# Cross-attention between two half-step, top-one-routed expert FFNs with layer norms

A Trainium2 kernel in raw Bass, and a series of changes to it. Each change is traced through the code, then its result is given.

The kernel routes each row to one of `E` experts, adds half of that expert's FFN output, runs cross-attention against `context`, and then routes and applies the experts a second time. SP issues the loads, Pool gathers and sorts rows and issues accumulating DMAs, ACT normalises and writes the high parts, DVE writes low parts and biases, and PE does the matmuls and transposes. Operands of the expert and attention matmuls are held as a high and a low `f32r` part, and their product is the sum of three partial products. For w1, ACT copies `WRAW` into `W1H` and its negative into `W1L` and counts `w1_split`; Pool DMAs then add w1 back onto `W1L` and count `w1_lo`. An expert's part of `WRAW` is reused for w2 once `w1_split` has counted that expert. Counted semaphores order all engines and the reuse of bytes between the `prep`, `ffn` and `att` buffer groups.

## The inputs

The reference program's inputs, by name, type and shape:

~~~text
L0_attn_x: float32 [16, 256, 128]
L0_attn_context: float32 [2, 256, 96]
L0_attn_Wq: float32 [128, 1024]
L0_attn_Wk: float32 [96, 1024]
L0_attn_Wv: float32 [96, 1024]
L0_attn_Wout: float32 [1024, 128]
L0_attn_bout: float32 [128]
L0_ffn_gate_w: float32 [8, 128]
L0_ffn_gate_b: float32 [8]
L0_ffn_expert_bias: float32 [8]
L0_ffn_w1: float32 [8, 128, 512]
L0_ffn_b1: float32 [8, 512]
L0_ffn_w2: float32 [8, 512, 128]
L0_ffn_b2: float32 [8, 128]
~~~

## The kernel

This version passes the check below. Parts that the changes do not touch are left out, as marked.

~~~python
import concourse.bass as bass
from concourse import mybir
from contextlib import ExitStack
P = 128
EPS = 1e-05
def macaron_kernel(nc, x, context, Wq, Wk, Wv, Wout, bout, gate_w, gate_b, expert_bias, w1, b1, w2, b2, out):
    fp32, f32r, i32, bf16, fp16 = (mybir.dt.float32, mybir.dt.float32r, mybir.dt.int32, mybir.dt.bfloat16,
                                   mybir.dt.float16)
    ALU = mybir.AluOpType
    ACT = mybir.ActivationFunctionType
    AX = mybir.AxisListType
    ds = bass.ds
    N = x.shape[0] * x.shape[1]
    D = x.shape[2]
    T = N // P
    KEYS = context.shape[0] * context.shape[1]
    KC = KEYS // P
    C = context.shape[2]
    H = Wq.shape[1] // D
    SCALE = float(D) ** -0.5
    SHARPEN = 1.5
    E, F = w1.shape[0], w1.shape[2]
    FC = F // P
    SLOTS = T + E - 1
    G = 4
    NG = T // G
    CH = 8
    NCH = T // CH
    HALF = T // 2
    ROW = D + 3
    SHIFT, RSTD, ID = D, D + 1, D + 2
    R = 12
    x_rows = x.rearrange("b n d -> (b n) d").rearrange("(p t) d -> p t d", t=T)
    out_rows = out.rearrange("b n d -> (b n) d")
    xs = nc.dram_tensor("x_stats", [N, ROW], fp32, kind="Internal").ap()
    xs_rows = xs.rearrange("(p t) w -> p t w", t=T)
    x1 = nc.dram_tensor("x1_packed", [N + P, ROW], fp32, kind="Internal").ap()
    REGION = T + 1
    EMPTY = SLOTS - T
    slots = nc.dram_tensor("slots", [(E * REGION + EMPTY) * P, ROW], fp32, kind="Internal").ap()
    slot_tiles = slots.rearrange("(j p) w -> p j w", p=P)
    ctx = ExitStack()
    with ctx:
        def sb(name, shape, dt, where=ctx):
            return where.enter_context(nc.sbuf_tensor(name, shape, dt))
        def sem(name):
            return ctx.enter_context(nc.semaphore(name))
        ROWS = sb("rows", [P, T, ROW], fp32)
        W1H = sb("w1_hi", [P, E, F], f32r)
        W1L = sb("w1_lo", [P, E, F], f32r)
        W2HL = sb("w2_hi_lo", [P, E, FC, 2, D], f32r)
        MH = sb("m_hi", [P, H, KEYS], f32r)
        ML = sb("m_lo", [P, H, KEYS], f32r)
        VWH = sb("vw_hi", [P, H, KC, D], f32r)
        VWL = sb("vw_lo", [P, H, KC, D], f32r)
        XN = sb("xn", [P, G, D], fp32)
        XNT = sb("xnT_or_oT", [P, G * P], fp32)
        XS = sb("slot_rows", [P, R, ROW], fp32)
        IDN = sb("ident", [P, P], fp32)
        BEFORE = sb("before", [P, P], bf16)
        ONES = sb("ones", [P, P], bf16)
        FILL = sb("fill", [P, ROW], fp32)
        NHALF = sb("nhalf", [P, CH], fp32)
        GWT = sb("gate_wT", [P, E], fp32)
        GBEB = sb("gate_b_expert_b", [P, E], fp32)
        BO = sb("bout", [P, 1], fp32)
        PREF = sb("pref", [P, E], fp32)
        TIDX = sb("tile_index", [P, SLOTS], fp32)
        BN = [sb(f"bn{k}", [P, G, 6], fp32) for k in range(2)]
        MV = sb("mean_var", [P, G, 2], fp32)
        VE = sb("var_eps", [P, G], fp32)
        RS = sb("rstd", [P, G], fp32)
        SH = sb("shift", [P, G], fp32)
        LG = sb("logits", [P, G, E], fp32)
        MX = sb("row_max", [P, G], fp32)
        OH = [sb(f"onehot{k}", [P, E, 1 + G], bf16) for k in range(2)]
        BASE = sb("region_base", [P, E, G], bf16)
        BASER = sb("region_row", [P, E], fp32)
        WRK = sb("route_work", [P, E, G], fp32)
        POSF = sb("pos_f", [P, G], fp32)
        POS = [sb(f"pos{k}", [P, G], i32) for k in range(2)]
        CNT = sb("counts", [P, 4, E], fp32)
        CNTI = sb("counts_int", [P, 2, E], i32)
        TAIL = sb("region_tail", [P, E], i32)
        ET = sb("expert_of_tile", [P, SLOTS], i32)
        TB = sb("block_of_tile", [P, SLOTS], i32)
        ISLOT = sb("row_of_slot", [P, SLOTS], i32)
        DOFF = sb("packed_row_of_tile", [P, SLOTS], i32)
        ETF = sb("tile_f", [P, SLOTS], fp32)
        SEL = sb("sel", [P, SLOTS, E], fp32)
        ONF = sb("ones_f", [P, 1], fp32)
        NM = sb("neg_max", [P, 4], fp32)
        SU = sb("row_sum", [P, 4], fp32)
        RI = sb("row_inv", [P, 4], fp32)
        with ExitStack() as prep:
            WQR = sb("wq", [P, H, D], fp32, prep)
            WKR = sb("wk", [C, H, D], fp32, prep)
            WVR = sb("wv", [C, H, D], fp32, prep)
            WOR = sb("wout", [P, H, D], fp32, prep)
            CTX = sb("ctx", [P, KC, C], fp32, prep)
            CTXT = sb("ctxT", [C, KEYS], fp32, prep)
            CM = sb("ctx_mean", [C, 2], fp32, prep)
            CTXK = sb("ctxT_sharp", [C, KEYS], fp32, prep)
            WT = sb("wqT_wkT_wvT", [P, P + 2 * C], fp32, prep)
            WW = sb("wk_wqT_and_wv_wout", [C, 2, D], fp32, prep)
            GWR = sb("gate_w", [E, D], fp32, prep)
            GM = sb("gate_w_mean", [E, 2], fp32, prep)
            GB = sb("gate_b", [P, E], fp32, prep)
            EB = sb("expert_bias", [P, E], fp32, prep)
            BN0 = sb("bn_first", [P, CH, 6], fp32, prep)
            OHA = sb("onehot_first", [P, T, E], bf16, prep)
            SUMS = sb("onehot_sums", [P, 2, E], bf16, prep)
# ... lines 113 to 115 left out
            RANK = sb("rank", [P, HALF], fp32, prep)
            RNI = sb("rank_int", [P, 2, HALF], i32, prep)
            LOF = sb("rank_low", [P, T], fp32, prep)
            HIF = sb("rank_high_rows", [P, T], fp32, prep)
            SWT = sb("start_by_tile", [P, T, E], fp32, prep)
            SIDX = sb("slot_of_row", [P, T], fp32, prep)
            IOT = sb("iota_h", [P, P], fp16, prep)
            VAL = sb("row_code", [P, T], fp32, prep)
            OHLX = sb("onehot_low_rest", [P, CH, P], fp16, prep)
            ISF = sb("row_of_slot_f", [P, 3, SLOTS], fp32, prep)
            WRAW = sb("w_raw", [P, E, F], fp32, prep)
        with ExitStack() as ffn:
            B1 = sb("b1", [P, E, F], fp32, ffn)
            B2 = sb("b2", [P, E, D], fp32, ffn)
            XSN = sb("slot_xn", [P, 2, D], fp32, ffn)
            XTH = sb("slot_xT_hi", [P, 2, P], f32r, ffn)
            XTL = sb("slot_xT_lo", [P, 2, P], f32r, ffn)
            HB = sb("h", [P, 3, F], fp32, ffn)
            HTH = sb("hT_hi", [P, 2, FC * P], f32r, ffn)
            HTL = sb("hT_lo", [P, 2, FC * P], f32r, ffn)
            YT = sb("y_lo_half", [P, 2, D], fp32, ffn)
        with ExitStack() as att:
            AXH = sb("xT_hi", [P, 2, G * P], f32r, att)
            AXL = sb("xT_lo", [P, 2, G * P], f32r, att)
            PR = sb("probs", [P, 4, KEYS], fp32, att)
            PTH = sb("probsT_hi", [P, 2, KC, G * P], f32r, att)
            PTL = sb("probsT_lo", [P, 2, KC, G * P], f32r, att)
        XTC = [XN[:, :, :].rearrange("p g d -> p (g d)"), XNT[:, :]]
        OHS = [a.bitcast(fp16)[:, 0:CH * SLOTS].rearrange("p (t j) -> p t j", t=CH) for a in XTC]
        OHL = [XS[:, :, :].rearrange("p r w -> p (r w)").bitcast(fp16)[:, c * CH * P:(c + 1) * CH * P]
               .rearrange("p (t q) -> p t q", t=CH) for c in range(NCH - 1)] + [OHLX[:, :, :]]
        BK = [ctx.enter_context(nc.psum_tensor(f"bank{i}", [P, 512], fp32)) for i in range(8)]
        x_in = [sem(f"x_in{k}") for k in range(NCH)]
        small_in, bout_in, ctx_in = sem("small_in"), sem("bout_in"), sem("ctx_in")
        attw_in = [sem(f"attw_in{k}") for k in range(2)]
        w_in = [sem(f"w1_then_w2_in{e}") for e in range(E)]
        xs_out = sem("x_stats_out")
        memsets, consts_ready, fill_ready = sem("memsets"), sem("consts_ready"), sem("fill_ready")
        gw_step, gate_ps, gate_ready = sem("gate_bias_and_weights"), sem("gate_ps"), sem("gate_ready")
        w1_split, w1_lo, w2_split, w2_lo = sem("w1_split"), sem("w1_lo_summed"), sem("w2_split"), sem("w2_lo_summed")
        ctxT_ps, ctxT_ready, ctx_mean, ctxK_ready = (sem("ctxT_ps"), sem("ctxT_ready"), sem("ctx_mean_ready"),
                                                    sem("ctxT_sharp_ready"))
        wT_ps, wT_ready, ww_ps, ww_ready = sem("wT_ps"), sem("wT_ready"), sem("ww_ps"), sem("ww_ready")
        m_ps, vw_ps = sem("m_ps"), sem("vw_ps")
        m_hi, m_lo = sem("m_hi"), sem("m_lo")
        vw_hi, vw_lo = sem("vw_hi"), sem("vw_lo")
        pool_passed, dve_passed = sem("pool_passed"), sem("dve_passed")
        x_bn, x_agg, x_ve, x_rstd, x_shift = (sem("x_bn"), sem("x_mean_var"), sem("x_var_eps"), sem("x_rstd"),
                                              sem("x_shift"))
        x_T, xT_kept, x_logits = sem("x_T"), sem("xT_kept"), sem("x_logits")
        pick_step, picked, sums_ready = sem("pick_step"), sem("picked"), sem("sums_ready")
# ... lines 167 to 201 left out
        HG = H * G
        UNITS = NG * HG
        LAG_T, LAG_AV = 3, 8
        XT_BANK, LOGIT_BANK, WT_BANK, WW_BANK = [0, 1], [2, 3], 4, 5
        M_BANK = [6, 6, 6, 1, 6, 1, 6, 1]
        VW_BANK = [7, 7, 7, 0, 7, 0, 7, 0]
        LOGITS, RANKS0, RANKS, TOTALS = 0, P, 0, 64
        TOTAL_BANK, PLACE_BANK, RANK_BANK = 2, 3, 7
        def rounds(slot):
            for n in range(UNITS + LAG_AV):
                slot(n)
        def unit(u):
            return 0 <= u < UNITS
        def after(n, s, back):
            g = n // HG - back
            return [g] if n % HG == s and 0 <= g < NG else []
        def ahead(n, s):
            return after(n, s, -1)
        def tiles(step, lags):
            for m in range(SLOTS + lags):
                step(m)
        CLOSE = SLOTS - 5
        def wait_rows(eng, r, j):
            if j >= CLOSE:
                eng.wait_ge(s_close, (SLOTS - CLOSE) * r + j - CLOSE + 1)
            else:
                eng.wait_ge(s_fin, CLOSE * r + j + 1)
        def live(m, lag):
            return 0 <= m - lag < SLOTS
        def users(k):
            return (SLOTS - 1 - k) // R + 1
        registers = [0]
        def register_of(eng, at, top):
            registers[0] += 1
            reg = eng.alloc_register(f"loaded{registers[0]}")
            eng.reg_load(reg, at)
            return eng.snap(reg, donate=True, min_val=0, max_val=top)
        def expert(eng, j):
            return register_of(eng, ET[0:1, j:j + 1], E - 1)
        def fill_tails(eng, experts_):
            eng.wait_ge(tail_ready, 1)
            for e in experts_:
                row = register_of(eng, TAIL[0:1, e:e + 1], E * REGION * P - P)
                eng.dma_start(slots[ds(row, P), :], FILL[:, :]).then_inc(tail_filled, 16)
        def apart(eng, passed):
            eng.sem_inc(passed, 1)
        def tiles_of_group(g):
            return range(G * g, G * g + G)
        @block.sync
        def _(sp):
            def load_x(c):
                sp.dma_start(ROWS[:, CH * c:CH * c + CH, 0:D], x_rows[:, CH * c:CH * c + CH, :]).then_inc(x_in[c], 16)
            def load_w1(e):
                sp.dma_start(WRAW[:, e, :], w1[e]).then_inc(w_in[e], 16)
            def load_w2(e):
                sp.wait_ge(w1_split, e + 1)
                sp.dma_start(WRAW[:, e, :].rearrange("p (c d) -> p c d", c=FC),
                             w2[e].rearrange("(c p) d -> p c d", p=P)).then_inc(w_in[e], 16)
            def load_biases(r):
                sp.dma_start(B1[:, :, :], b1.partition_broadcast(P)).then_inc(b1_in, 16)
                if r == 0:
                    sp.wait_ge(m_ps, H)
                    sp.wait_ge(vw_ps, H)
                sp.dma_start(B2[:, :, :], b2.partition_broadcast(P)).then_inc(b2_in, 16)
            def load_heads(k, names):
                hs = slice(H // 2 * k, H // 2 * (k + 1))
                if "q" in names:
# ... lines 269 to 296 left out
            def load_group(g):
                sp.dma_start(ROWS[:, G * g:G * g + G, :],
                             x1[G * P * g:G * P * (g + 1), :].rearrange("(p i) w -> p i w", i=G))\
                    .then_inc(x1_in[min(g, 1)], 16)
            def last_tile(g):
                return min(G * (g + 1) + E - 2, SLOTS - 1)
# ... lines 303 to 336 left out
        def _(pool):
# ... lines 338 to 358 left out
            def consts_of_second_routing():
                pool.iota(BASE[:, :, :], pattern=[[REGION, E], [0, G]], base=0, channel_multiplier=0,
                          allow_small_or_imprecise_dtypes=True)
                pool.iota(BASER[:, :], pattern=[[REGION * P, E]], base=0, channel_multiplier=0,
                          allow_small_or_imprecise_dtypes=True)
                pool.iota(TIDX[:, :], pattern=[[1, SLOTS]], base=0, channel_multiplier=0,
                          allow_small_or_imprecise_dtypes=True).then_inc(consts_ready, 1)
                pool.iota(FILL[:, ID:ID + 1].bitcast(i32), pattern=[[0, 1]], base=N, channel_multiplier=0)\
                    .then_inc(fill_ready, 1)
            for c in range(NCH):
                own = slice(CH * c, CH * c + CH)
                pool.wait_ge(x_ve, c + 1)
                apart(pool, pool_passed)
                pool.tensor_tensor(ROWS[:, own, RSTD], ROWS[:, own, RSTD], NHALF[:, :], ALU.pow).then_inc(x_rstd, 1)
                if c == 0:
                    consts_of_second_routing()
            def w1_low(k):
                pool.wait_ge(w1_split, 2 * k + 2)
                apart(pool, pool_passed)
                pool.dma_start(W1L[:, 2 * k:2 * k + 2, :], w1[2 * k:2 * k + 2].rearrange("e d f -> d e f"),
                               accum_op=ALU.add).then_inc(w1_lo, 16)
            def w2_low(k):
                pool.wait_ge(w2_split, 2 * k + 2)
                apart(pool, pool_passed)
                pool.dma_start(W2HL[:, 2 * k:2 * k + 2, :, 1, :],
                               w2[2 * k:2 * k + 2].rearrange("e (c p) d -> p e c d", p=P),
                               accum_op=ALU.add).then_inc(w2_lo, 16)
            for k in range(E // 2):
                w1_low(k)
            def gather(j):
                if j >= SLOTS:
                    return
                if j == 0:
                    pool.wait_ge(islot_ready, 1)
                    pool.wait_ge(xs_out, 16 * NCH)
                if j >= R:
                    pool.wait_ge(x1_out, 16 * (j - R + 1))
                apart(pool, pool_passed)
                pool.indirect_dma_start(XS[:, j % R, :], None, xs, bass.IndirectOffsetOnAxis(
                    ap=ISLOT[:, j:j + 1], axis=0), bounds_check=N - 1, oob_is_err=False)\
                    .then_inc(pool_moved[j % R], 16)
            def add_low(r, j):
                pool.wait_ge(s_yhi, SLOTS * r + j + 1)
                pool.wait_ge(s_ylo, SLOTS * r + j + 1)
                apart(pool, pool_passed)
                if j < CLOSE:
                    pool.tensor_tensor(XS[:, j % R, 0:D], XS[:, j % R, 0:D], YT[:, j % 2, :], ALU.add)\
                        .then_inc(s_fin, 1)
            def ln_power(job):
                pool.wait_ge(ln_ve, job + 1)
                apart(pool, pool_passed)
                pool.tensor_tensor(RS[:, :], VE[:, :], NHALF[:, 0:G], ALU.pow).then_inc(ln_rstd, 1)
            LEAD = 7
            for j in range(LEAD):
                gather(j)
                if 1 <= j <= E // 2:
                    w2_low(j - 1)
            for j in range(SLOTS):
                gather(j + LEAD)
                add_low(0, j)
                if j == CLOSE - 1:
                    ln_power(0)
            def x2_power(g):
                own = slice(G * g, G * g + G)
                pool.wait_ge(x2_ve, g + 1)
                apart(pool, pool_passed)
                pool.tensor_tensor(ROWS[:, own, RSTD], ROWS[:, own, RSTD], NHALF[:, 0:G], ALU.pow)\
                    .then_inc(x2_rstd, 1)
            def sort_tile(g, i):
                if i == 0:
                    pool.wait_ge(pos_ready, g + 1)
                    pool.wait_ge(x2_shift, g + 1)
                    apart(pool, pool_passed)
                pool.indirect_dma_start(slots, bass.IndirectOffsetOnAxis(ap=POS[g % 2][:, i:i + 1], axis=0),
                                        ROWS[:, G * g + i, :], None).then_inc(sorted_rows[g % 2], 16)
            def slot(n):
                if n and unit(n - 1):
                    u = n - 1
                    pool.wait_ge(row_inv, u + 1)
                    apart(pool, pool_passed)
                    pool.tensor_scalar(PR[:, u % 4, :], PR[:, u % 4, :], RI[:, u % 4:u % 4 + 1], 1.0,
                                       ALU.mult, ALU.mult).then_inc(normed, 1)
# ... lines 441 to 453 left out
            def step(m):
                if live(m, 5):
                    j = m - 5
                    add_low(1, j)
                    wait_rows(pool, 1, j)
                    apart(pool, pool_passed)
                    pool.indirect_dma_start(
                        out_rows, bass.IndirectOffsetOnAxis(ap=XS[:, j % R, ID:ID + 1].bitcast(i32), axis=0),
# ... lines 462 to 464 left out
        def _(act):
# ... lines 466 to 474 left out
            def xT_keep(q):
                act.wait_ge(x_T, q + 1)
                if q >= 2:
                    act.wait_ge(x_logits, q - 1)
                act.activation(XTC[q % 2], BK[XT_BANK[q % 2]][:, :], ACT.Copy).then_inc(xT_kept, 1)
            def wT_evac(h):
                act.wait_ge(wT_ps, h + 1)
                if h:
                    act.wait_ge(ww_ps, h)
                act.activation(WT[:, :], BK[WT_BANK][:, 0:P + 2 * C], ACT.Copy).then_inc(wT_ready, 1)
            def ww_evac(h):
                act.wait_ge(ww_ps, h + 1)
                if h:
                    act.wait_ge(m_ps, h)
                    act.wait_ge(vw_ps, h)
                act.activation(WW[:, :, :].rearrange("c s d -> c (s d)"), BK[WW_BANK][0:C, 0:2 * D], ACT.Copy)\
                    .then_inc(ww_ready, 1)
            def products(h):
                act.wait_ge(m_ps, h + 1)
                act.activation(MH[:, h, :], BK[M_BANK[h]][:, :], ACT.Copy).then_inc(m_hi, 1)
                act.wait_ge(vw_ps, h + 1)
                act.activation(VWH[:, h, :, :].rearrange("p c d -> p (c d)"), BK[VW_BANK[h]][:, :], ACT.Copy)\
                    .then_inc(vw_hi, 1)
            def w1_high(e):
                act.wait_ge(w_in[e], 16)
                act.activation(W1H[:, e, :], WRAW[:, e, :], ACT.Copy)
                act.activation(W1L[:, e, :], WRAW[:, e, :], ACT.Copy, scale=-1.0).then_inc(w1_split, 1)
            def w2_high(e):
                act.wait_ge(w_in[e], 32)
                raw = WRAW[:, e, :].rearrange("p (c d) -> p c d", c=FC)
                act.activation(W2HL[:, e, :, 0, :], raw, ACT.Copy)
                act.activation(W2HL[:, e, :, 1, :], raw, ACT.Copy, scale=-1.0).then_inc(w2_split, 1)
            act.wait_ge(consts_ready, 1)
            act.activation(SU[:, :], IDN[:, 0:4], ACT.Copy)
            xT_keep(0)
            xT_keep(1)
            act.wait_ge(ctxT_ps, 1)
            act.activation(CTXT[:, :], BK[M_BANK[0]][0:C, :], ACT.Copy, accum_out=CM[:, 0:1]).then_inc(ctxT_ready, 1)
            act.wait_ge(ctx_mean, 1)
            act.activation(CTXK[:, :], CTXT[:, :], ACT.Identity, bias=CM[:, 1:2], scale=SHARPEN * SCALE)\
                .then_inc(ctxK_ready, 1)
            wT_evac(0)
            ww_evac(0)
# ... lines 518 to 538 left out
            def ln_norm(job, tiles_):
# ... lines 540 to 542 left out
                for i in tiles_:
                    last = act.activation(XN[:, i, :], ROWS[:, G * job + i, 0:D], ACT.Identity, bias=SH[:, i:i + 1],
                                          scale=RS[:, i:i + 1])
                if i == G - 1:
                    last.then_inc(ln_xn, 1)
            def ln_keep(job, bank):
                act.wait_ge(ln_T, job + 1)
                act.activation(AXH[:, job % 2, :], BK[bank][:, :], ACT.Copy).then_inc(xT_hi, 1)
            def experts(r):
                def slot_norm(m):
                    act.wait_ge((slot_in if r else pool_moved)[m % R], 16 * (m // R + 1))
                    if m >= 2:
                        act.wait_ge(s_xT, SLOTS * r + m - 1)
                    act.activation(XSN[:, m % 2, :], XS[:, m % R, 0:D], ACT.Identity,
                                   bias=XS[:, m % R, SHIFT:SHIFT + 1], scale=XS[:, m % R, RSTD:RSTD + 1])\
                        .then_inc(s_xn, 1)
                def step(m):
                    if live(m, 5):
                        j = m - 5
                        act.wait_ge(s_y, SLOTS * r + j + 1)
                        if j >= 2:
                            wait_rows(act, r, j - 2)
                        act.activation(YT[:, j % 2, :], BK[6 + j % 2][:, D:2 * D], ACT.Copy, scale=0.5)\
                            .then_inc(s_ylo, 1)
                    if live(m, 3):
                        j = m - 3
                        act.wait_ge(s_hT, SLOTS * r + j + 1)
                        if j >= 2:
                            act.wait_ge(s_y, SLOTS * r + j - 1)
                        elif j == 0 and r == 0:
                            act.wait_ge(w2_split, 4)
                        act.activation(HTH[:, j % 2, :], BK[4 + j % 2][:, :], ACT.Relu).then_inc(s_hhi, 1)
                    if live(m, 0):
                        act.wait_ge(s_xT, SLOTS * r + m + 1)
                        if m >= 2:
                            act.wait_ge(s_h, SLOTS * r + m - 1)
                        act.activation(XTH[:, m % 2, :], BK[m % 2][:, 0:P], ACT.Copy).then_inc(s_xhi, 1)
                    if live(m, -1):
                        slot_norm(m + 1)
                    if r == 0 and m == SLOTS + 1:
                        ln_norm(0, range(G // 2, G))
                    if r == 0 and m == SLOTS + 3:
                        act.wait_ge(s_hb, SLOTS)
                        ln_keep(0, 1)
                if r == 1:
                    fill_tails(act, range(1, E, 2))
                slot_norm(0)
                tiles(step, 5)
            experts(0)
            def slot(n):
# ... lines 593 to 598 left out
                if unit(n - LAG_T):
                    u = n - LAG_T
                    act.wait_ge(pT_ps, u + 1)
                    if u == 0:
                        wait_rows(act, 0, SLOTS - 1)
                    if u % G == 0 and u // G >= 2:
                        act.wait_ge(av, G * (u // G) - G)
                    act.activation(PTH[:, (u // G) % 2, :, (u % G) * P:(u % G + 1) * P],
                                   BK[2 + u % 2][:, :].rearrange("p (c q) -> p c q", c=KC), ACT.Copy)\
                        .then_inc(pT_hi, 1)
                for i in range(G):
# ... lines 610 to 624 left out
            def x2T_evac(g):
                act.wait_ge(x2_T, g + 1)
                act.wait_ge(oT_ps, g + 1)
                act.activation(XNT[:, :], BK[7][:, :], ACT.Copy).then_inc(x2T_kept, 1)
            rounds(slot)
            o_evac(NG - 1)
# ... lines 631 to 633 left out
        def _(dve):
# ... lines 635 to 650 left out
            def shift_of(rows_):
                return v.scalar_tensor_tensor(out=ROWS[:, rows_, SHIFT], in0=ROWS[:, rows_, SHIFT], scalar=-1.0,
                                              in1=ROWS[:, rows_, RSTD], op0=ALU.mult, op1=ALU.mult)
            def x_shift_of(c):
                dve.wait_ge(x_rstd, c + 1)
                shift_of(slice(CH * c, CH * c + CH)).then_inc(x_shift, 1)
# ... lines 657 to 690 left out
            def split_ranks(hf):
# ... lines 692 to 704 left out
                dve.wait_ge(rank0_step, done + 5)
                v.tensor_tensor(HIF[:, own], RANK[:, :], LOF[:, own], ALU.subtract)
            def low_onehots(c):
                for i in range(CH):
                    t = CH * c + i
                    last = v.tensor_scalar(OHL[c][:, i, :], IOT[:, :], LOF[:, t:t + 1], None, ALU.is_equal)
                last.then_inc(low_ready, 1)
            def link(ins, step, count):
                count[0] += 1
                ins.then_inc(step, 1)
                dve.wait_ge(step, count[0])
# ... lines 716 to 725 left out
            def experts_of_tiles(r):
                step, count = table_step[r], table_count[r]
                link(v.tensor_tensor(SEL[:, :, :], per_tile(ends), TIDX[:, :].unsqueeze(2).to_broadcast([P, SLOTS, E]),
                                     ALU.is_le), step, count)
                link(v.tensor_reduce(ETF[:, :], SEL[:, :, :], AX.X, ALU.add), step, count)
                ins = v.tensor_scalar(ET[:, :], ETF[:, :], float(E - 1), None, ALU.min)
                if r == 0:
                    ins.then_inc(routed, 1)
                else:
                    link(ins, step, count)
            total0 = BK[TOTAL_BANK][:, 0:E]
            total1 = BK[RANK_BANK][:, TOTALS:TOTALS + E]
            def places():
                dve.wait_ge(total_ps, 1)
                count_tiles(0, total0)
                step, count = table_step[0], table_count[0]
                link(v.tensor_tensor(starts, ends, tiles_of, ALU.subtract), step, count)
                link(v.tensor_tensor(SWT[:, :, :], OHA[:, :, :], starts.unsqueeze(1).to_broadcast([P, T, E]), ALU.mult),
                     step, count)
# ... lines 745 to 765 left out
            def packed_rows():
                step, count = table_step[0], table_count[0]
                link(v.tensor_scalar(spare, tiles_of, float(P), None, ALU.mult), step, count)
                link(v.tensor_tensor(spare, spare, total0, ALU.subtract), step, count)
                link(v.tensor_tensor(SEL[:, :, :], SEL[:, :, :], per_tile(spare), ALU.mult), step, count)
                dve.wait_ge(routed, 1)
                link(v.tensor_reduce(ETF[:, :], SEL[:, :, :], AX.X, ALU.add), step, count)
                link(v.scalar_tensor_tensor(out=ETF[:, :], in0=TIDX[:, :], scalar=float(P), in1=ETF[:, :],
                                            op0=ALU.mult, op1=ALU.subtract), step, count)
                v.tensor_scalar(DOFF[:, :], ETF[:, :], float(N), None, ALU.min).then_inc(packed_ready, 1)
            def blocks_of_tiles():
                dve.wait_ge(total_ps, 2)
                v.tensor_tensor(TAIL[:, :], total1, BASER[:, :], ALU.add).then_inc(tail_ready, 1)
                count_tiles(1, total1)
                step, count = table_step[1], table_count[1]
                link(v.tensor_scalar(spare, tiles_of, -1.0, float(REGION), ALU.mult, ALU.add), step, count)
                experts_of_tiles(1)
                link(v.tensor_tensor(SEL[:, :, :], SEL[:, :, :], per_tile(spare), ALU.mult), step, count)
                link(v.tensor_reduce(ETF[:, :], SEL[:, :, :], AX.X, ALU.add), step, count)
                v.tensor_tensor(TB[:, :], ETF[:, :], TIDX[:, :], ALU.add).then_inc(routed, 1)
            def head(h):
                dve.wait_ge(m_hi, h + 1)
                v.tensor_tensor(ML[:, h, :], BK[M_BANK[h]][:, :], MH[:, h, :].bitcast(fp32), ALU.subtract)\
                    .then_inc(m_lo, 1)
                dve.wait_ge(vw_hi, h + 1)
                v.tensor_tensor(VWL[:, h, :, :].rearrange("p c d -> p (c d)"), BK[VW_BANK[h]][:, :],
                                VWH[:, h, :, :].rearrange("p c d -> p (c d)").bitcast(fp32), ALU.subtract)\
                    .then_inc(vw_lo, 1)
            gate_weights()
            x_stats(0)
            x_moments(0)
            dve.wait_ge(gate_ps, 1)
# ... lines 798 to 828 left out
            low_onehots(3)
            slot_onehots(0)
            slot_onehots(1)
            head(5)
            slot_onehots(2)
            slot_onehots(3)
            head(6)
            rows_of_slots()
            experts_of_tiles(0)
            head(7)
            packed_rows()
            def ln_stats(job, tiles_):
                for i in tiles_:
                    last = v.bn_stats(BN[0][:, i, :], ROWS[:, G * job + i, 0:D])
                if i == G - 1:
                    last.then_inc(ln_bn, 1)
            def ln_moments(job):
                dve.wait_ge(ln_bn, job + 1)
                if job:
                    dve.wait_ge(ln_xn, job)
                for i in range(G):
                    last = v.bn_aggr(MV[:, i, :], BN[0][:, i, :])
                last.then_inc(ln_agg, 1)
                dve.wait_ge(ln_agg, job + 1)
                v.tensor_scalar(VE[:, :], MV[:, :, 1], EPS, None, ALU.add).then_inc(ln_ve, 1)
            def ln_shift_of(job):
                dve.wait_ge(ln_rstd, job + 1)
                v.scalar_tensor_tensor(out=SH[:, :], in0=MV[:, :, 0], scalar=-1.0, in1=RS[:, :],
                                       op0=ALU.mult, op1=ALU.mult).then_inc(ln_shift, 1)
# ... lines 858 to 863 left out
            def xT_low(job, bank, cols):
                dve.wait_ge(xT_hi, job + 1)
                last = v.tensor_tensor(AXL[:, job % 2, cols], BK[bank][:, cols], AXH[:, job % 2, cols].bitcast(fp32),
                                       ALU.subtract)
                if cols.stop == G * P:
                    last.then_inc(xT_lo, 1)
            def experts(r):
                def step(m):
                    if m == 2:
                        dve.wait_ge(b2_in, 16 * (r + 1))
                        v.tensor_scalar(B2[:, :, :], B2[:, :, :], 0.5, None, ALU.mult).then_inc(bias_half, 1)
                        dve.wait_ge(bias_half, r + 1)
                        dve.wait_ge(b1_in, 16 * (r + 1))
                    if live(m, 2):
                        j = m - 2
                        e = expert(dve, j)
                        dve.wait_ge(s_h, SLOTS * r + j + 1)
                        if j >= 3:
                            dve.wait_ge(s_hT, SLOTS * r + j - 2)
                        v.tensor_tensor(HB[:, j % 3, :].unsqueeze(1), BK[2 + j % 2][:, :].unsqueeze(1),
                                        B1[:, ds(e, 1), :], ALU.add).then_inc(s_hb, 1)
                        row = XS[:, j % R, 0:D].unsqueeze(1)
                        v.tensor_tensor(row, row, B2[:, ds(e, 1), :], ALU.add).then_inc(s_xb, 1)
                    if live(m, 5):
                        j = m - 5
                        row = XS[:, j % R, 0:D]
                        dve.wait_ge(s_ylo, SLOTS * r + j + 1)
                        dve.wait_ge(s_xb, SLOTS * r + j + 1)
                        v.scalar_tensor_tensor(out=row, in0=BK[6 + j % 2][:, 0:D], scalar=0.5, in1=row,
                                               op0=ALU.mult, op1=ALU.add).then_inc(s_yhi, 1)
                        if j >= CLOSE:
                            dve.wait_ge(s_yhi, SLOTS * r + j + 1)
                            v.tensor_tensor(row, row, YT[:, j % 2, :], ALU.add).then_inc(s_close, 1)
                    if live(m, 3):
                        j = m - 3
                        dve.wait_ge(s_hhi, SLOTS * r + j + 1)
                        v.scalar_tensor_tensor(out=HTL[:, j % 2, :], in0=BK[4 + j % 2][:, :], scalar=0.0,
                                               in1=HTH[:, j % 2, :].bitcast(fp32), op0=ALU.max,
                                               op1=ALU.subtract).then_inc(s_hlo, 1)
                    if live(m, 0):
                        dve.wait_ge(s_xhi, SLOTS * r + m + 1)
                        v.tensor_tensor(XTL[:, m % 2, :], BK[m % 2][:, 0:P], XTH[:, m % 2, :].bitcast(fp32),
                                        ALU.subtract).then_inc(s_xlo, 1)
                    if r == 0 and m == SLOTS - 2:
                        dve.wait_ge(x1_in[0], 16)
                        ln_stats(0, range(G))
                        ln_moments(0)
                    if r == 0 and m == SLOTS + 1:
                        ln_shift_of(0)
                        ln_first()
                tiles(step, 5)
            experts(0)
            xT_low(0, 1, slice(0, G * P))
            def new_row(g, i):
                dve.wait_ge(oT_ps, g + 1)
                row = ROWS[:, G * g + i, 0:D]
                v.tensor_tensor(row, row, BK[7][:, i * D:(i + 1) * D], ALU.add).then_inc(x2_ready, 1)
            def x2_stats(g, i):
                dve.wait_ge(x2_ready, G * g + i + 1)
                last = v.bn_stats(BN[1][:, i, :], ROWS[:, G * g + i, 0:D])
                if i == G - 1:
                    last.then_inc(x2_bn, 1)
# ... lines 926 to 933 left out
            def x2_shift_of(g):
                dve.wait_ge(x2_rstd, g + 1)
                shift_of(slice(G * g, G * g + G)).then_inc(x2_shift, 1)
            CHAIN = 6
# ... lines 938 to 986 left out
            def slot(n):
# ... lines 988 to 991 left out
                if unit(n - LAG_T - 1):
# ... lines 993 to 995 left out
                    v.tensor_tensor(PTL[at], BK[2 + u % 2][:, :].rearrange("p (c q) -> p c q", c=KC),
                                    PTH[at].bitcast(fp32), ALU.subtract).then_inc(pT_lo, 1)
                if unit(n - 1):
                    u = n - 1
# ... lines 1000 to 1039 left out
        def _(pe):
# ... lines 1041 to 1076 left out
            def slot_rows(c):
                pe.wait_ge(low_ready, c + 1)
                pe.wait_ge(place_ready, c + 1)
                for i in range(CH):
                    t = CH * c + i
                    last = pe.matmul(BK[PLACE_BANK][:, 0:SLOTS], OHL[c][:, i, :], OHS[c % 2][:, i, :],
                                     start=(t == 0), stop=(t == T - 1))
                last.then_inc(place_ps, 1)
            def three(out_, wh, wl, mh, ml, start, stop):
                pe.matmul(out_, wh, mh, start=start, stop=False)
                pe.matmul(out_, wh, ml, start=False, stop=False)
                return pe.matmul(out_, wl, mh, start=False, stop=stop)
            def xn_transposes(job, bank):
                pe.wait_ge(ln_xn, job + 1)
                for i in range(G):
                    last = pe.transpose(BK[bank][:, i * P:(i + 1) * P], XN[:, i, :], IDN[:, :])
                last.then_inc(ln_T, 1)
            def experts(r):
                def step(m):
                    if live(m, 1):
                        e1 = expert(pe, m - 1)
                    if live(m, 3):
                        j = m - 3
                        pe.wait_ge(s_hb, SLOTS * r + j + 1)
                        for c in range(FC):
                            last = pe.transpose(BK[4 + j % 2][:, c * P:(c + 1) * P], HB[:, j % 3, c * P:(c + 1) * P],
                                                IDN[:, :])
                        last.then_inc(s_hT, 1)
                    if m == 4 and r == 0:
                        pe.wait_ge(w2_lo, 16 * (E // 2))
                    if live(m, 4):
                        j = m - 4
                        e = expert(pe, j)
                        pe.wait_ge(s_hlo, SLOTS * r + j + 1)
                        if j >= 2:
                            pe.wait_ge(s_yhi, SLOTS * r + j - 1)
                        for c in range(FC):
                            pe.matmul(BK[6 + j % 2][:, 0:2 * D].rearrange("p (a s d) -> p a s d", a=1, s=2),
                                      HTH[:, j % 2, c * P:(c + 1) * P], W2HL[:, ds(e, 1), c, :, :],
                                      start=(c == 0), stop=False)
                            last = pe.matmul(BK[6 + j % 2][:, 0:D].unsqueeze(1), HTL[:, j % 2, c * P:(c + 1) * P],
                                             W2HL[:, ds(e, 1), c, 0, :], start=False, stop=(c == FC - 1))
                        last.then_inc(s_y, 1)
                    if live(m, 0):
                        pe.wait_ge(s_xn, SLOTS * r + m + 1)
                        pe.transpose(BK[m % 2][:, 0:P], XSN[:, m % 2, :], IDN[:, :]).then_inc(s_xT, 1)
                    if live(m, 1):
                        j = m - 1
                        pe.wait_ge(s_xlo, SLOTS * r + j + 1)
                        three(BK[2 + j % 2][:, :].unsqueeze(1), XTH[:, j % 2, :], XTL[:, j % 2, :],
                              W1H[:, ds(e1, 1), :], W1L[:, ds(e1, 1), :], True, True).then_inc(s_h, 1)
                    if r == 0 and m == SLOTS + 2:
                        pe.wait_ge(xn_first, 1)
                        xn_transposes(0, 1)
                tiles(step, 4)
# ... lines 1132 to 1192 left out
                if s == 3:
                    ranks0(1)
                    totals0()
                if s == 5:
                    pe.wait_ge(consts_ready, 2)
                    slot_rows(0)
                    slot_rows(1)
                if s == 6:
                    slot_rows(2)
                    slot_rows(3)
            pe.wait_ge(m_lo, H)
            pe.wait_ge(w1_lo, 16 * (E // 2))
            pe.wait_ge(vw_lo, H)
            pe.wait_ge(routed, 1)
            experts(0)
            def slot(n):
                if unit(n):
                    u = n
                    g, h, i = u // HG, (u // G) % H, u % G
                    if u % HG == 0:
                        pe.wait_ge(xT_lo, g + 1)
                    if u >= 2:
                        pe.wait_ge(probs, u - 1)
# ... lines 1216 to 1218 left out
                if unit(n - LAG_AV):
# ... lines 1220 to 1222 left out
                    if c == 0:
                        pe.wait_ge(pT_lo, G * hh + G)
                        if h == 0 and g >= 2:
                            pe.wait_ge(o_kept, g - 1)
                    three(BK[4 + g % 2][:, :], VWH[:, h, c, :], VWL[:, h, c, :], PTH[:, hh % 2, c, :],
                          PTL[:, hh % 2, c, :], h == 0 and c == 0, h == H - 1 and c == KC - 1).then_inc(av, 1)
                if unit(n - LAG_T):
                    u = n - LAG_T
# ... lines 1231 to 1255 left out
            def x2_transposes(g):
                pe.wait_ge(x2_ready, G * g + G)
                for i in range(G):
                    last = pe.transpose(BK[7][:, i * P:(i + 1) * P], ROWS[:, G * g + i, 0:D], IDN[:, :])
                last.then_inc(x2_T, 1)
# ... lines 1261 to 1278 left out
            def totals1():
                pe.wait_ge(sum_ready, NG)
                pe.wait_ge(ranked, NG)
                pe.matmul(total_out, ONES[:, :], OH[0][:, :, 0], start=True, stop=True).then_inc(total_ps, 1)
# ... lines 1283 to 1291 left out
_INS = ["L0_attn_x", "L0_attn_context", "L0_attn_Wq", "L0_attn_Wk", "L0_attn_Wv", "L0_attn_Wout", "L0_attn_bout",
        "L0_ffn_gate_w", "L0_ffn_gate_b", "L0_ffn_expert_bias", "L0_ffn_w1", "L0_ffn_b1", "L0_ffn_w2", "L0_ffn_b2"]
def kernel(**inputs):
# ... lines 1295 to 1300 left out
    for name in _INS:
        a = _np.ascontiguousarray(inputs[name])
        arrays[f"in_{name}"] = a
        args.append(nc.dram_tensor(f"in_{name}", a.shape, _mybir.dt.from_np(a.dtype), kind="ExternalInput").ap())
    shape = tuple(inputs["L0_attn_x"].shape)
    out = nc.dram_tensor("out_0", shape, _mybir.dt.float32, kind="ExternalOutput").ap()
# ... lines 1307 to 1310 left out
~~~

## The check

Each version is built for the chip and then run in the instruction-level simulator with its race detector on. The run must end, and the outputs must be finite and agree with the reference within bounds. A version can fail by a data race (a PSUM bank conflict among them), a semaphore race, a deadlock, NaN or inf, wrong values, a read of memory that it has not written, or a refusal by the build. The simulator fills memory that was never written with NaN and refuses most reads of bytes that still belong to an earlier tile.

## Change 1, to the kernel above

This one passes the check and is taken as given; some later changes start from it.

~~~diff
--- before.py
+++ after.py
@@ -152,7 +152,9 @@
         xs_out = sem("x_stats_out")
         memsets, consts_ready, fill_ready = sem("memsets"), sem("consts_ready"), sem("fill_ready")
         gw_step, gate_ps, gate_ready = sem("gate_bias_and_weights"), sem("gate_ps"), sem("gate_ready")
-        w1_split, w1_lo, w2_split, w2_lo = sem("w1_split"), sem("w1_lo_summed"), sem("w2_split"), sem("w2_lo_summed")
+        w1_acc = sem("w1_acc")
+        w1_neg = sem("w1_neg")
+        w1_hi, w1_lo, w2_hi, w2_lo = sem("w1_hi"), sem("w1_lo"), sem("w2_hi"), sem("w2_lo")
         ctxT_ps, ctxT_ready, ctx_mean, ctxK_ready = (sem("ctxT_ps"), sem("ctxT_ready"), sem("ctx_mean_ready"),
                                                     sem("ctxT_sharp_ready"))
         wT_ps, wT_ready, ww_ps, ww_ready = sem("wT_ps"), sem("wT_ready"), sem("ww_ps"), sem("ww_ready")
@@ -254,7 +256,7 @@
             def load_w1(e):
                 sp.dma_start(WRAW[:, e, :], w1[e]).then_inc(w_in[e], 16)
             def load_w2(e):
-                sp.wait_ge(w1_split, e + 1)
+                sp.wait_ge(w1_lo, e + 1)
                 sp.dma_start(WRAW[:, e, :].rearrange("p (c d) -> p c d", c=FC),
                              w2[e].rearrange("(c p) d -> p c d", p=P)).then_inc(w_in[e], 16)
             def load_biases(r):
@@ -372,19 +374,13 @@
                 pool.tensor_tensor(ROWS[:, own, RSTD], ROWS[:, own, RSTD], NHALF[:, :], ALU.pow).then_inc(x_rstd, 1)
                 if c == 0:
                     consts_of_second_routing()
-            def w1_low(k):
-                pool.wait_ge(w1_split, 2 * k + 2)
+            for e in range(E):
+                pool.wait_ge(w1_hi, e + 1)
                 apart(pool, pool_passed)
-                pool.dma_start(W1L[:, 2 * k:2 * k + 2, :], w1[2 * k:2 * k + 2].rearrange("e d f -> d e f"),
-                               accum_op=ALU.add).then_inc(w1_lo, 16)
-            def w2_low(k):
-                pool.wait_ge(w2_split, 2 * k + 2)
-                apart(pool, pool_passed)
-                pool.dma_start(W2HL[:, 2 * k:2 * k + 2, :, 1, :],
-                               w2[2 * k:2 * k + 2].rearrange("e (c p) d -> p e c d", p=P),
-                               accum_op=ALU.add).then_inc(w2_lo, 16)
-            for k in range(E // 2):
-                w1_low(k)
+                pool.dma_start(W1L[:, e, :], w1[e], accum_op=ALU.add).then_inc(w1_acc, 16)
+            pool.wait_ge(w1_acc, 16 * E)
+            apart(pool, pool_passed)
+            pool.sem_inc(w1_lo, E)
             def gather(j):
                 if j >= SLOTS:
                     return
@@ -411,8 +407,6 @@
             LEAD = 7
             for j in range(LEAD):
                 gather(j)
-                if 1 <= j <= E // 2:
-                    w2_low(j - 1)
             for j in range(SLOTS):
                 gather(j + LEAD)
                 add_low(0, j)
@@ -497,13 +491,13 @@
                     .then_inc(vw_hi, 1)
             def w1_high(e):
                 act.wait_ge(w_in[e], 16)
-                act.activation(W1H[:, e, :], WRAW[:, e, :], ACT.Copy)
-                act.activation(W1L[:, e, :], WRAW[:, e, :], ACT.Copy, scale=-1.0).then_inc(w1_split, 1)
+                act.activation(W1H[:, e, :], WRAW[:, e, :], ACT.Copy).then_inc(w1_neg, 1)
+                act.wait_ge(w1_neg, e + 1)
+                act.activation(W1L[:, e, :], W1H[:, e, :].bitcast(fp32), ACT.Copy, scale=-1.0).then_inc(w1_hi, 1)
             def w2_high(e):
                 act.wait_ge(w_in[e], 32)
-                raw = WRAW[:, e, :].rearrange("p (c d) -> p c d", c=FC)
-                act.activation(W2HL[:, e, :, 0, :], raw, ACT.Copy)
-                act.activation(W2HL[:, e, :, 1, :], raw, ACT.Copy, scale=-1.0).then_inc(w2_split, 1)
+                act.activation(W2HL[:, e, :, 0, :], WRAW[:, e, :].rearrange("p (c d) -> p c d", c=FC), ACT.Copy)\
+                    .then_inc(w2_hi, 1)
             act.wait_ge(consts_ready, 1)
             act.activation(SU[:, :], IDN[:, 0:4], ACT.Copy)
             xT_keep(0)
@@ -570,7 +564,7 @@
                         if j >= 2:
                             act.wait_ge(s_y, SLOTS * r + j - 1)
                         elif j == 0 and r == 0:
-                            act.wait_ge(w2_split, 4)
+                            act.wait_ge(w2_lo, 4)
                         act.activation(HTH[:, j % 2, :], BK[4 + j % 2][:, :], ACT.Relu).then_inc(s_hhi, 1)
                     if live(m, 0):
                         act.wait_ge(s_xT, SLOTS * r + m + 1)
@@ -783,6 +777,10 @@
                 link(v.tensor_tensor(SEL[:, :, :], SEL[:, :, :], per_tile(spare), ALU.mult), step, count)
                 link(v.tensor_reduce(ETF[:, :], SEL[:, :, :], AX.X, ALU.add), step, count)
                 v.tensor_tensor(TB[:, :], ETF[:, :], TIDX[:, :], ALU.add).then_inc(routed, 1)
+            def w2_low(e):
+                dve.wait_ge(w2_hi, e + 1)
+                v.tensor_tensor(W2HL[:, e, :, 1, :], WRAW[:, e, :].rearrange("p (c d) -> p c d", c=FC),
+                                W2HL[:, e, :, 0, :].bitcast(fp32), ALU.subtract).then_inc(w2_lo, 1)
             def head(h):
                 dve.wait_ge(m_hi, h + 1)
                 v.tensor_tensor(ML[:, h, :], BK[M_BANK[h]][:, :], MH[:, h, :].bitcast(fp32), ALU.subtract)\
@@ -837,6 +835,8 @@
             experts_of_tiles(0)
             head(7)
             packed_rows()
+            w2_low(0)
+            w2_low(1)
             def ln_stats(job, tiles_):
                 for i in tiles_:
                     last = v.bn_stats(BN[0][:, i, :], ROWS[:, G * job + i, 0:D])
@@ -904,6 +904,9 @@
                         dve.wait_ge(s_xhi, SLOTS * r + m + 1)
                         v.tensor_tensor(XTL[:, m % 2, :], BK[m % 2][:, 0:P], XTH[:, m % 2, :].bitcast(fp32),
                                         ALU.subtract).then_inc(s_xlo, 1)
+                    if r == 0 and m < 3:
+                        w2_low(2 * m + 2)
+                        w2_low(2 * m + 3)
                     if r == 0 and m == SLOTS - 2:
                         dve.wait_ge(x1_in[0], 16)
                         ln_stats(0, range(G))
@@ -1103,7 +1106,7 @@
                                                 IDN[:, :])
                         last.then_inc(s_hT, 1)
                     if m == 4 and r == 0:
-                        pe.wait_ge(w2_lo, 16 * (E // 2))
+                        pe.wait_ge(w2_lo, E)
                     if live(m, 4):
                         j = m - 4
                         e = expert(pe, j)
@@ -1201,7 +1204,7 @@
                     slot_rows(2)
                     slot_rows(3)
             pe.wait_ge(m_lo, H)
-            pe.wait_ge(w1_lo, 16 * (E // 2))
+            pe.wait_ge(w1_lo, E)
             pe.wait_ge(vw_lo, H)
             pe.wait_ge(routed, 1)
             experts(0)
~~~

## Change 2, on top of change 1

~~~diff
--- before.py
+++ after.py
@@ -152,7 +152,7 @@
         xs_out = sem("x_stats_out")
         memsets, consts_ready, fill_ready = sem("memsets"), sem("consts_ready"), sem("fill_ready")
         gw_step, gate_ps, gate_ready = sem("gate_bias_and_weights"), sem("gate_ps"), sem("gate_ready")
-        w1_acc = sem("w1_acc")
+        w1_acc = [sem(f"w1_acc{e}") for e in range(2)] * 4
         w1_neg = sem("w1_neg")
         w1_hi, w1_lo, w2_hi, w2_lo = sem("w1_hi"), sem("w1_lo"), sem("w2_hi"), sem("w2_lo")
         ctxT_ps, ctxT_ready, ctx_mean, ctxK_ready = (sem("ctxT_ps"), sem("ctxT_ready"), sem("ctx_mean_ready"),
@@ -377,10 +377,11 @@
             for e in range(E):
                 pool.wait_ge(w1_hi, e + 1)
                 apart(pool, pool_passed)
-                pool.dma_start(W1L[:, e, :], w1[e], accum_op=ALU.add).then_inc(w1_acc, 16)
-            pool.wait_ge(w1_acc, 16 * E)
-            apart(pool, pool_passed)
-            pool.sem_inc(w1_lo, E)
+                pool.dma_start(W1L[:, e, :], w1[e], accum_op=ALU.add).then_inc(w1_acc[e], 16)
+            for e in range(E):
+                pool.wait_ge(w1_acc[e], 16)
+                apart(pool, pool_passed)
+                pool.sem_inc(w1_lo, 1)
             def gather(j):
                 if j >= SLOTS:
                     return
~~~

The single `w1_acc` becomes a list of two semaphores repeated four times, and Pool now waits for 16 per expert and raises `w1_lo` by one each time. Two things are to be checked: whether `w1_acc[e]` at 16 proves that expert `e`'s own accumulation into `W1L` has landed, and whether `w1_lo` at `E` orders all accumulations before the matmuls that read `W1L`.

`[sem(f"w1_acc{e}") for e in range(2)] * 4` has eight entries but only two semaphores: entries 0, 2, 4 and 6 are one, entries 1, 3, 5 and 7 the other. The first Pool loop issues the accumulations one after another, each waiting only for `w1_hi`, none for an earlier accumulation. Each semaphore therefore collects 4 × 16 = 64 from DMAs that can be in flight together. The Trainium skill's page "DMA: Bandwidth & Descriptors" states that 16 engines finish independently and that in-flight DMAs sharing a semaphore fill each other's counts. The first `pool.wait_ge(w1_acc[e], 16)`, at `e` = 0, can thus be met by expert 0's own 16 steps or by a mixture of steps from experts 0, 2, 4 and 6. It does not prove that expert 0's accumulation has landed.

The waits at `e` = 2, 4 and 6 test the same semaphore at 16 and pass at once; those at 3, 5 and 7 do the same on the other after the wait at 1. `w1_lo` reaches 8 with 48 of 64 increments on each semaphore possibly outstanding. PE can then pass `pe.wait_ge(w1_lo, E)` during accumulation. The ambiguous Pool wait comes first, since it precedes every `pool.sem_inc(w1_lo, 1)`.

Verdict: it fails with a semaphore race.

Result: the version failed with a semaphore race.

~~~text
SemaphoreRace: Pool (I-794) waits for semaphore $124 w1_acc0 >= 16, which can be met by Pool (I-771) (incremented it to 16) and also by Pool (I-789) (incremented it to 64): on hardware the wait may pass after either.
~~~

## Change 3, on top of change 1

~~~diff
--- before.py
+++ after.py
@@ -377,10 +377,8 @@
             for e in range(E):
                 pool.wait_ge(w1_hi, e + 1)
                 apart(pool, pool_passed)
-                pool.dma_start(W1L[:, e, :], w1[e], accum_op=ALU.add).then_inc(w1_acc, 16)
-            pool.wait_ge(w1_acc, 16 * E)
-            apart(pool, pool_passed)
-            pool.sem_inc(w1_lo, E)
+                pool.tensor_tensor(W1L[:, e, :], WRAW[:, e, :], W1H[:, e, :].bitcast(fp32), ALU.subtract)\
+                    .then_inc(w1_lo, 1)
             def gather(j):
                 if j >= SLOTS:
                     return
~~~

Pool now computes `W1L` by subtracting `W1H` from `WRAW` and raises `w1_lo` per expert, replacing the accumulating DMAs and their final wait. Two things are to be checked: whether `w1_hi` at `e + 1` orders ACT's writes of `W1H` and `W1L` before Pool's instruction, and whether `w1_lo` at `e + 1` means all w1 reads of `WRAW[:, e, :]` are over before `load_w2(e)` overwrites it.

`w1_high(e)` copies into `W1H` with one increment of `w1_neg`, waits for `w1_neg` at `e + 1`, then writes the negated `W1L` and raises `w1_hi`. With one increment per call, only ascending calls pass. When `w1_hi` is `e + 1`, the `W1H` copy has been waited for and the `W1L` write has completed. Pool's `pool.wait_ge(w1_hi, e + 1)` precedes its subtraction, so Pool reads a finished `W1H[:, e, :]` and overwrites `W1L[:, e, :]` after ACT. `WRAW` is covered by ACT's own wait on `w_in[e]`.

Three instructions are involved before w2 arrives: the copy and the subtraction read `WRAW[:, e, :]`, while the negation reads `W1H`. `w1_lo` gains 1 per subtraction. The Trainium skill's "GPSIMD Engine Reference" says an instruction completes when all eight cores are done, and each core works in order, so a count of `e + 1` includes expert `e`. `load_w2(e)` waits for exactly that.

PE's wait for `E` needs every subtraction. These increments need a subset of what `pool.sem_inc(w1_lo, E)` needed in the version it starts from, so no circle is added.

Verdict: it passes the check.

Result: the version passed the check.

## Change 4, on top of change 3

~~~diff
--- before.py
+++ after.py
@@ -152,7 +152,7 @@
         xs_out = sem("x_stats_out")
         memsets, consts_ready, fill_ready = sem("memsets"), sem("consts_ready"), sem("fill_ready")
         gw_step, gate_ps, gate_ready = sem("gate_bias_and_weights"), sem("gate_ps"), sem("gate_ready")
-        w1_acc = sem("w1_acc")
+        w1_acc = [sem(f"w1_acc{e}") for e in range(2)] * 4
         w1_neg = sem("w1_neg")
         w1_hi, w1_lo, w2_hi, w2_lo = sem("w1_hi"), sem("w1_lo"), sem("w2_hi"), sem("w2_lo")
         ctxT_ps, ctxT_ready, ctx_mean, ctxK_ready = (sem("ctxT_ps"), sem("ctxT_ready"), sem("ctx_mean_ready"),
@@ -489,9 +489,7 @@
                     .then_inc(vw_hi, 1)
             def w1_high(e):
                 act.wait_ge(w_in[e], 16)
-                act.activation(W1H[:, e, :], WRAW[:, e, :], ACT.Copy).then_inc(w1_neg, 1)
-                act.wait_ge(w1_neg, e + 1)
-                act.activation(W1L[:, e, :], W1H[:, e, :].bitcast(fp32), ACT.Copy, scale=-1.0).then_inc(w1_hi, 1)
+                act.activation(W1H[:, e, :], WRAW[:, e, :], ACT.Copy).then_inc(w1_hi, 1)
             def w2_high(e):
                 act.wait_ge(w_in[e], 32)
                 act.activation(W2HL[:, e, :, 0, :], WRAW[:, e, :].rearrange("p (c d) -> p c d", c=FC), ACT.Copy)\
~~~

The negated write of `W1L` leaves `w1_high`, the `W1H` copy now raises `w1_hi`, and `w1_acc` is declared as two semaphores repeated in a list. Two things are to be checked: whether no remaining instruction waits on or increments `w1_acc` or `w1_neg`, and whether Pool's subtraction writes all of `W1L[:, e, :]` without needing its earlier contents.

`w1_neg` has two uses, `.then_inc(w1_neg, 1)` and `act.wait_ge(w1_neg, e + 1)`, both in `w1_high`, and the diff deletes both. In the version it starts from, Pool's loop is a wait on `w1_hi`, `apart(pool, pool_passed)` and a subtraction that raises `w1_lo`; it does not touch `w1_acc`. Both names entered through printed diffs, so their uses are accounted for. The new list holds two semaphores under eight entries, and with no wait or increment on them this sharing cannot make a count ambiguous.

Pool's `tensor_tensor` takes `WRAW[:, e, :]` and `W1H[:, e, :]` as inputs and `W1L[:, e, :]` as output, with no `accum_op`. Earlier contents of `W1L` are therefore not read, and the loop over `E` = 8 experts fills all of `[P, E, F]`. `w1_hi` is now attached to the `W1H` copy and fires on its completion; ACT's queue is strict FIFO, and the `w1_neg` wait in the version it starts from let only ascending calls pass, so `e + 1` covers that copy.

PE starts `experts(0)` after `pe.wait_ge(w1_lo, E)`, which needs all eight subtractions. `load_w2(e)` waits for `w1_lo` at `e + 1`, after both reads of `WRAW[:, e, :]`.

Verdict: it passes the check.

Result: the version passed the check.
